# A change to a kernel

A Trainium2 kernel in Tile for eight cores. Each change is traced through the code before it is run; then its result is given, and at the end why.

## The inputs

From the reference program:

~~~python
kernel_name = 'mk_prb_d1_jaxref_r8_3d8673'
~~~

The reference program's inputs, by name, type and shape, before any split over the cores:

~~~text
L0_attn_x: bfloat16 [2, 1024, 256]
L0_attn_qkv_w: bfloat16 [16, 48]
L0_attn_conv_w0: bfloat16 [8, 1, 3, 3]
L0_attn_conv_b0: bfloat16 [8]
L0_attn_conv_w1: bfloat16 [8, 1, 3, 3]
L0_attn_conv_b1: bfloat16 [8]
L0_attn_proj_w: bfloat16 [16, 16]
L0_attn_proj_b: bfloat16 [16]
L0_attn_ln_w: bfloat16 [16]
L0_attn_ln_b: bfloat16 [16]
L0_ffn_gate_weight: bfloat16 [16, 256]
L0_ffn_e_score_correction_bias: bfloat16 [16]
L0_ffn_gate_proj: bfloat16 [16, 176, 256]
L0_ffn_up_proj: bfloat16 [16, 176, 256]
L0_ffn_down_proj: bfloat16 [16, 256, 176]
L0_ffn_shared_gate_w: bfloat16 [352, 256]
L0_ffn_shared_up_w: bfloat16 [352, 256]
L0_ffn_shared_down_w: bfloat16 [256, 352]
~~~

## The kernel

This version passes the check below. Lines that stand in the diff are not repeated here, as marked.

~~~python
# ... lines 1 to 3 stand in the diff
A = mybir.AluOpType
F = mybir.ActivationFunctionType
X = mybir.AxisListType.X
BF = mybir.dt.bfloat16
F32 = mybir.dt.float32
I32 = mybir.dt.int32
ALL = ("core_a", "core_b", "hbm")
def input_shard_spec():
    return {
        "L0_ffn_gate_proj": (ALL, None, None),
# ... lines 14 to 19 stand in the diff
    c["ident"] = np.eye(128)
    c["m8"] = (p[:, None] // 16 == np.arange(8)[None]).astype(float)
    c["mi"] = ((p[:, None] // 8) % 8 == np.arange(8)[None]).astype(float)
    c["ones"] = (p[:, None] // 8 == np.arange(16)[None]).astype(float)
    sh = np.zeros((128, 3, 8))
    for d in range(3):
# ... lines 26 to 55 stand in the diff
    def nosync(later, first):
        tc.add_manual_dep(
            later.ins,
            first.ins.name,
# ... lines 60 to 66 stand in the diff
            return pp.tile(list(shape), dt, name=name, tag="mm", bufs=5)
# ... lines 68 to 74 stand in the diff
        for k in gsrc:
# ... lines 76 to 86 stand in the diff
            SY.dma_start(
                out=dn[:, hh, 0:352].rearrange("p (e i) -> p e i", e=2),
                in_=ins["L0_ffn_down_proj"][:, hh * 128 : hh * 128 + 128, :].rearrange("e h i -> h e i"),
            )
        SY.dma_start(out=xf_[:], in_=xfv[pid // 4, pid % 4])
        for k, (e, s) in gsrc.items():
            SY.dma_start(out=wn[k][0:96, 2, :], in_=ef[k][256:352, :])
            SY.dma_start(out=wn[k][96:128, 2, :], in_=ins[s][bass.ds(pid * 32, 32), :])
        sd = ins["L0_ffn_shared_down_w"].rearrange("(hh p) i -> p hh i", p=128)
        SY.dma_start(out=dn[:, :, 352:384], in_=sd[:, :, bass.ds(pid * 32, 32)])
# ... lines 97 to 105 stand in the diff
        for i in range(2):
            G.dma_start(
                out=s17[8 * i : 8 * i + 8, 16:25],
                in_=ins[f"L0_attn_conv_w{i}"].rearrange("c o a b -> c (o a b)"),
            )
            G.dma_start(out=s17[8 * i : 8 * i + 8, 25:26], in_=ins[f"L0_attn_conv_b{i}"][:][:, None])
        gw = sb.tile([16, 256], BF, name="gw")
        G.dma_start(out=gw[:], in_=ins["L0_ffn_gate_weight"][:, :])
        rbias = sb.tile([128, 16], BF, name="rbias")
        G.dma_start(out=rbias[:], in_=ins["L0_ffn_e_score_correction_bias"][:][None, :].broadcast_to([128, 16]))
        tiny = C["tiny"].rearrange("p (a e) -> p a e", a=2)
        lnw = sb.tile([128, 16], BF, name="lnw")
# ... lines 118 to 233 stand in the diff
            for i, w in enumerate("gu"):
                for hh in range(2):
                    o = i * 256 + hh * 128
                    T.transpose(pk[:, o : o + 128], wn[w][:, k, hh * 128 : hh * 128 + 128], C["ident"])
# ... lines 238 to 277 stand in the diff
                    for j2 in range(2):
                        jp = jh * 2 + j2
                        T.matmul(
                            p1[:, j2, :],
                            kr[:, n, 2 * jp : 2 * jp + 2].rearrange("p a b c -> p (a b c)"),
                            xt[:, hh, :],
                            start=True,
# ... lines 285 to 333 stand in the diff
        G.tensor_copy(idf[:], C["ident"])
        pxf = psum("pxf", (128, 2, 256))
        for f in range(2):
            for hh in range(2):
                T.transpose(pxf[:, hh, f * 128 : f * 128 + 128], xnf[:, f, hh * 128 : hh * 128 + 128], idf[:])
        xtb = sb.tile([128, 2, 256], BF, name="xtb")
        xtf = sb.tile([128, 2, 256], F32, name="xtf")
        S.copy(xtb[:], pxf[:])
        V.tensor_copy(xtf[:], pxf[:])
        pgw = psum("pgw", (128, 2, 16), BF)
        for hh in range(2):
            T.transpose(pgw[:, hh, :], gw[:, hh * 128 : hh * 128 + 128], C["ident"][0:16, 0:16])
        gwt = sb.tile([128, 2, 16], F32, name="gwt")
        V.tensor_copy(gwt[:], pgw[:])
# ... lines 348 to 356 stand in the diff
        S.activation(sg[:], plg[:], F.Exp, scale=-1.0)
        V.tensor_scalar(sg[:], sg[:], 1.0, None, A.add)
        V.reciprocal(sg[:], sg[:])
        sc = small("scb")
        V.tensor_tensor(sc[:], sg[:], rbias[:, None, :].broadcast_to([128, 2, 16]), A.add)
        s4 = sc[:].rearrange("p f (g e) -> p (f g) e", e=4)
        m2 = small("m2", (128, 8, 2))
        a2 = small("a2", (128, 8, 2))
        V.tensor_tensor(m2[:], s4[:, :, 0:2], s4[:, :, 2:4], A.max)
        V.tensor_tensor(a2[:], s4[:, :, 0:2], s4[:, :, 2:4], A.add)
        gs = small("gs", (128, 8))
        g2 = small("g2", (128, 8))
        V.tensor_tensor(gs[:], m2[:, :, 0], m2[:, :, 1], A.add)
        V.tensor_tensor(g2[:], a2[:, :, 0], a2[:, :, 1], A.max)
        V.tensor_tensor(gs[:], gs[:], g2[:], A.max)
        gv = gs[:].rearrange("p (f g) -> p f g", f=2)
        h1 = small("h1", (128, 2, 2))
        h2 = small("h2", (128, 2, 2))
        V.tensor_tensor(h1[:], gv[:, :, 0:2], gv[:, :, 2:4], A.max)
        V.tensor_tensor(h2[:], gv[:, :, 0:2], gv[:, :, 2:4], A.min)
        t2 = small("t2", (128, 2))
        V.tensor_tensor(t2[:], h1[:, :, 0], h1[:, :, 1], A.min)
        t3 = small("t3", (128, 2))
        V.tensor_tensor(t3[:], h2[:, :, 0], h2[:, :, 1], A.max)
        V.tensor_tensor(t2[:], t2[:], t3[:], A.max)
        gm = small("gm", (128, 2, 4))
        V.tensor_tensor(gm[:], gv, t2[:, :, None].broadcast_to([128, 2, 4]), A.is_ge)
        gme = gm[:].rearrange("p f g -> p (f g)")[:, :, None].broadcast_to([128, 8, 4])
# ... lines 385 to 392 stand in the diff
        top = small("top", (128, 2, 8))
        for f in range(2):
            V.max(top[:, f, :], tmp[:, f, :])
        sel = small("sel")
        V.tensor_tensor(sel[:], tmp[:], top[:, :, 5:6].broadcast_to([128, 2, 16]), A.is_ge)
        V.tensor_tensor(sel[:], sel[:], sg[:], A.mult)
        den = small("den", (128, 2))
        V.tensor_reduce(den[:], sel[:], X, A.add)
        V.tensor_scalar(den[:], den[:], 1e-20, None, A.add)
        V.reciprocal(den[:], den[:])
        comb = small("comb")
        V.scalar_tensor_tensor(comb[:], sel[:], 2.5, den[:, :, None].broadcast_to([128, 2, 16]), A.mult, A.mult)
        pct = psum("pct", (16, 256))
# ... lines 406 to 412 stand in the diff
        cbe = cbdram[0:16, :].rearrange("(r e) t -> e r t", e=2)
        for k, parts in enumerate([[(0, 128, 0)], [(0, 48, 0), (48, 128, 1)], [(0, 96, 1), (96, 128, 2)]]):
# ... lines 415 to 431 stand in the diff
            else:
                nosync(m, first)
# ... lines 434 to 477 stand in the diff
        sq = sb.tile([128, 32, 16], F32, name="sq")
        S.activation(sq[:], attv, F.Square)
# ... lines 480 to 495 stand in the diff
            A.add,
        )
        SY.dma_start(out=zdram[:, :].rearrange("(a p) f -> p a f", p=128), in_=z[:].rearrange("p a c t -> p a (c t)"))
        gz = sb.tile([128, 2, 256], BF, name="gz")
        SY.dma_start(
            out=gz[:].rearrange("p s (v t) -> p (s v) t", v=16),
            in_=zdram[:, :].rearrange("(k sv) (c t) -> c k sv t", k=8, c=16),
        )
        hres = sb.tile([128, 2, 256], F32, name="hres")
        G.tensor_tensor(hres[:], gz[:], xf_[:], A.add)
        pl = psum("pl", (128, 640), BF)
        for i, w in enumerate("gu"):
            for hh in range(2):
                T.transpose(
                    pl[:, i * 192 + hh * 96 : i * 192 + hh * 96 + 96],
                    wn[w][0:96, 3, hh * 128 : hh * 128 + 128],
                    C["ident"][0:96, 0:96],
                )
        for hh in range(2):
            T.transpose(pl[0:96, 384 + hh * 128 : 512 + hh * 128], dn[:, hh, 384:480], C["ident"])
# ... lines 516 to 528 stand in the diff
                    for hh in range(2):
                        if k == "l":
# ... lines 531 to 564 stand in the diff
~~~

## The check

Each version is built for the chip and then run in the instruction-level simulator with its race detector on. The run must end, and the outputs must be finite and agree with the reference within bounds. A version can fail by a data race, a semaphore race, a deadlock, NaN or inf, wrong values, a read of memory that it has not written, or a refusal by the build. The simulator fills memory that was never written with NaN and refuses most reads of bytes that still belong to an earlier tile. Tile gives a tile its slot at its first write; tiles of one tag take their slots in the order in which the code first writes them, while other ready work may be reordered; a deadlock over slots is found when the kernel is built. The race detector takes semaphore waits and drains, with what follows from them, as order. Queue order serves between TensorE's matmuls and transposes, except in the row-tile case below; on another engine it does not order a compute instruction's write after an earlier compute instruction's read, whatever the distance. It also counts as data races, when nothing orders them, two engines on one PSUM bank and 32-partition quadrant, reads included; two matmuls from different row tiles of one tiling mode into one bank and quadrant; and two Pool instructions in which different Q7 cores both read or both write the same 16 partitions, the cores being counted from each operand's start partition. A wait on an engine's compute instruction covers its earlier compute instructions. Most reads of SBUF or PSUM bytes last written under another tensor's name are refused, padding included.

## Change 1, to the kernel above

~~~diff
--- before.py
+++ after.py
@@ -1,3 +1,4 @@
+import ml_dtypes
 import numpy as np
 import concourse.bass as bass
 from concourse import mybir
@@ -14,6 +15,12 @@
         "L0_ffn_up_proj": (ALL, None, None),
         "L0_ffn_down_proj": (ALL, None, None),
     }
+def _pack(c):
+    off, o = {}, 0
+    for k, v in c.items():
+        off[k] = (o, v.shape[1])
+        o += v.shape[1]
+    return np.concatenate(list(c.values()), 1).astype(ml_dtypes.bfloat16), off
 def _consts():
     p = np.arange(128)
     c = {}
@@ -26,30 +33,26 @@
         sh[:64, d, :] = (p[:64, None] // 8) == (np.arange(8)[None] + d - 1)
     c["sh"] = sh.reshape(128, 24)
     c["tiny"] = np.tile((np.arange(16) + 1.0) * 1e-30, (128, 2))
-    r16 = np.zeros((128, 128))
-    r16[:16] = p[None, :] % 16 == np.arange(16)[:, None]
-    c["r16"] = r16
-    r8a = np.zeros((128, 128))
-    r8a[:8] = p[None, :] % 8 == np.arange(8)[:, None]
-    r8b = np.zeros((128, 128))
-    r8b[8:16] = p[None, :] % 8 == np.arange(8)[:, None]
-    c["r8a"] = r8a
-    c["r8b"] = r8b
-    off, o = {}, 0
-    for k, v in c.items():
-        off[k] = (o, v.shape[1])
-        o += v.shape[1]
-    return np.concatenate(list(c.values()), 1).astype(np.float32), off
+    js, i_ = (p // 8) % 8, p % 8
+    rp = np.zeros((128, 4, 128))
+    for jp in range(4):
+        rp[:, jp, :] = (js[:, None] == 2 * jp + p[None] // 64) & (i_[:, None] == (p[None] // 8) % 8)
+    e = {"rep": rp.reshape(128, 512)}
+    d = {}
+    d["r16"] = (p[None, :] % 16 == np.arange(16)[:, None]).astype(float)
+    d["r8a"] = (p[None, :] % 8 == np.arange(16)[:, None]).astype(float)
+    d["r8b"] = (p[None, :] % 8 + 8 == np.arange(16)[:, None]).astype(float)
+    return _pack(c), _pack(d), _pack(e)
 def kernel(tc, ins, outs):
     nc = tc.nc
     V, S, G, T, SY = nc.vector, nc.scalar, nc.gpsimd, nc.tensor, nc.sync
     x = ins["L0_attn_x"]
     out = outs[0]
     GROUPS = [list(range(8))]
-    cnp, coff = _consts()
-    NC_ = cnp.shape[1]
-    import ml_dtypes
-    cdram = nc.inline_tensor(cnp.astype(ml_dtypes.bfloat16), name="kconsts")
+    (cnp, coff), (dnp, doff), (enp, _) = _consts()
+    cdram = nc.inline_tensor(cnp, name="kconsts")
+    ddram = nc.inline_tensor(dnp, name="kselect")
+    edram = nc.inline_tensor(enp, name="kreplicate")
     zdram = nc.dram_tensor("zperm", [256, 256], BF)
     cbdram = nc.dram_tensor("combt", [17, 256], BF)
     pid = nc.partition_id()
@@ -60,7 +63,7 @@
             mybir.DependencyInfo(mybir.DependencyClass.NoSync, mybir.DependencyReason.DATA),
             reason="bank opens first",
         )
-    with tc.sbuf_pool(name="sb", bufs=1) as sb, tc.sbuf_pool(name="wk", bufs=3) as wk, tc.psum_pool(
+    with tc.sbuf_pool(name="sb", bufs=1) as sb, tc.sbuf_pool(name="wk", bufs=4) as wk, tc.psum_pool(
         name="ps", bufs=1
     ) as pp:
         def psum(name, shape=(128, 512), dt=F32):
@@ -68,7 +71,7 @@
         xa = sb.tile([128, 2, 256], BF, name="xa")
         xf_ = sb.tile([128, 2, 256], BF, name="xf")
         xrows = x.rearrange("b h w -> (b h) w")
-        cst = sb.tile([128, NC_], BF, name="cst")
+        cst = sb.tile([128, cnp.shape[1]], BF, name="cst")
         C = {k: cst[:, o : o + n] for k, (o, n) in coff.items()}
         wn = {}
         gsrc = {"g": ("L0_ffn_gate_proj", "L0_ffn_shared_gate_w"), "u": ("L0_ffn_up_proj", "L0_ffn_shared_up_w")}
@@ -76,11 +79,11 @@
             wn[k] = sb.tile([128, 4, 256], BF, name=f"wn{k}")
         dn = sb.tile([128, 2, 480], BF, name="dn")
         ef = {k: ins[e].rearrange("e i h -> (e i) h") for k, (e, s) in gsrc.items()}
-        SY.dma_start(out=cst[:], in_=cdram[:, :])
         xav = xrows.rearrange("(b a k q r) w -> b q a k r w", b=2, a=2, k=4, q=4, r=32)
         xfv = xrows.rearrange("(b p q s) w -> b q p s w", b=2, p=128, q=4, s=2)
         for a in range(2):
-            SY.dma_start(out=xa[:, a, :], in_=xav[pid // 4, pid % 4, a])
+            S.dma_start(out=xa[:, a, :], in_=xav[pid // 4, pid % 4, a])
+        SY.dma_start(out=cst[:], in_=cdram[:, :])
         for k in gsrc:
             SY.dma_start(out=wn[k][:, 0:2, :], in_=ef[k][0:256, :].rearrange("(k p) h -> p k h", p=128))
         for hh in range(2):
@@ -97,9 +100,14 @@
         for k, (e, s) in gsrc.items():
             SY.dma_start(out=wn[k][0:96, 3, :], in_=ins[s][256:352, :])
         SY.dma_start(out=dn[:, :, 384:480], in_=sd[:, :, 256:352])
+        repc = sb.tile([128, 4, 128], BF, name="repc")
+        SY.dma_start(out=repc[:], in_=edram[:, :].rearrange("p (j m) -> p j m", j=4))
         s17 = sb.tile([17, 26], BF, name="s17")
         V.memset(s17[:], 1.0)
         wq = sb.tile([16, 48], BF, name="wq")
+        sel_ = sb.tile([16, dnp.shape[1]], BF, name="sel_")
+        D = {k: sel_[:, o : o + n] for k, (o, n) in doff.items()}
+        G.dma_start(out=sel_[:], in_=ddram[:, :])
         G.dma_start(out=wq[:], in_=ins["L0_attn_qkv_w"][:, :])
         G.dma_start(out=s17[0:16, 0:16], in_=ins["L0_attn_proj_w"][:, :])
         G.dma_start(out=s17[16:17, 0:16], in_=ins["L0_attn_proj_b"][:][None, :])
@@ -118,116 +126,9 @@
         G.dma_start(out=lnw[:], in_=ins["L0_attn_ln_w"][:][None, :].broadcast_to([128, 16]))
         lnb = sb.tile([128, 16], BF, name="lnb")
         G.dma_start(out=lnb[:], in_=ins["L0_attn_ln_b"][:][None, :].broadcast_to([128, 16]))
-        def rsqrt(v, shape, iters=3):
-            n = "rs%d" % nc_count()
-            yi = sb.tile(shape, I32, name=n + "i")
-            V.tensor_scalar(yi[:], v.bitcast(I32), 1, None, A.logical_shift_right)
-            V.tensor_scalar(yi[:], yi[:], -1.0, float(0x5F3759DF), A.mult, A.add)
-            y = yi[:].bitcast(F32)
-            t = sb.tile(shape, F32, name=n + "t")
-            yo = sb.tile(shape, F32, name=n + "y")
-            for i in range(iters):
-                V.tensor_tensor(t[:], y, y, A.mult)
-                V.scalar_tensor_tensor(t[:], t[:], -0.5, v, A.mult, A.mult)
-                V.scalar_tensor_tensor(yo[:], t[:], 1.5, y, A.add, A.mult)
-                y = yo[:]
-            return y
-        cnt = [0]
-        def nc_count():
-            cnt[0] += 1
-            return cnt[0]
-        def layernorm(src, dst, name):
-            st = sb.tile([128, 2, 6], F32, name=name + "st")
-            mv = sb.tile([128, 2, 2], F32, name=name + "mv")
-            for a in range(2):
-                V.bn_stats(st[:, a, :], src[:, a, :])
-            for a in range(2):
-                V.bn_aggr(mv[:, a, :], st[:, a, :])
-            ve = sb.tile([128, 2], F32, name=name + "ve")
-            V.tensor_scalar(ve[:], mv[:, :, 1], 1e-5, None, A.add)
-            r = rsqrt(ve[:], [128, 2])
-            for a in range(2):
-                V.tensor_scalar(dst[:, a, :], src[:, a, :], mv[:, a, 0:1], r[:, a : a + 1], A.subtract, A.mult)
-        xna = sb.tile([128, 2, 256], BF, name="xna")
-        layernorm(xa, xna, "la")
-        pt = psum("xtp", (128, 2, 256), BF)
-        for a in range(2):
-            for hh in range(2):
-                T.transpose(pt[:, hh, a * 128 : a * 128 + 128], xna[:, a, hh * 128 : hh * 128 + 128], C["ident"])
-        xt = sb.tile([128, 2, 256], BF, name="xt")
-        V.tensor_copy(xt[:], pt[:])
-        pw = psum("pw", (128, 48))
-        T.matmul(pw[:], C["r16"][0:16, :], wq[:], start=True, stop=True)
-        bd = sb.tile([128, 6, 8, 8], BF, name="bd")
-        m8 = C["m8"]
-        wrep = sb.tile([128, 48], BF, name="wrep")
-        S.copy(wrep[:], pw[:])
-        for gi in range(6):
-            V.tensor_tensor(
-                bd[:, gi, :, :],
-                m8[:, :, None].broadcast_to([128, 8, 8]),
-                wrep[:, gi * 8 : gi * 8 + 8][:, None, :].broadcast_to([128, 8, 8]),
-                A.mult,
-            )
-        dup = sb.tile([128, 2, 2, 64], BF, name="dup")
-        for br in range(2):
-            for jj in range(2):
-                G.tensor_copy(dup[:, br, jj, :], bd[:, br].rearrange("p t c -> p (t c)"))
-        kr = sb.tile([128, 2, 8, 8, 8], BF, name="kr")
-        for n, gi in ((0, 2), (1, 4)):
-            V.tensor_copy(kr[:, n], bd[:, gi][:, :, None, :].broadcast_to([128, 8, 8, 8]))
-        msum = sb.tile([17, 1], F32, name="msum")
-        V.tensor_reduce(msum[:], s17[:, 0:16], X, A.add)
-        V.tensor_scalar(msum[:], msum[:], 1.0 / 16, None, A.mult)
-        c17 = sb.tile([17, 25], BF, name="c17")
-        V.tensor_scalar(c17[:, 0:16], s17[:, 0:16], msum[:], None, A.subtract)
-        V.tensor_copy(c17[:, 16:25], s17[:, 16:25])
-        pj = psum("pj", (128, 2, 25))
-        T.matmul(pj[:, 0, :], C["r8a"][0:16, :], c17[0:16, :], start=True, stop=True)
-        T.matmul(pj[:, 1, :], C["r8b"][0:16, :], c17[0:16, :], start=True, stop=True)
-        pjs = sb.tile([128, 2, 25], F32, name="pjs")
-        S.copy(pjs[:], pj[:])
-        pb = sb.tile([128, 2, 8, 16], BF, name="pb")
-        for br in range(2):
-            V.tensor_tensor(
-                pb[:, br],
-                C["mi"][:, :, None].broadcast_to([128, 8, 16]),
-                pjs[:, br, 0:16][:, None, :].broadcast_to([128, 8, 16]),
-                A.mult,
-            )
-        tsh = sb.tile([64, 8], F32, name="tsh")
-        sh = C["sh"].rearrange("p (d i) -> p d i", d=3)
-        V.tensor_scalar(tsh[:], sh[0:64, 0, :], pjs[0:64, 0, 19:20], None, A.mult)
-        for d in (1, 2):
-            V.scalar_tensor_tensor(tsh[:], sh[0:64, d, :], pjs[0:64, 0, 19 + d : 20 + d], tsh[:], A.mult, A.add)
-        cr = sb.tile([64, 4, 128], BF, name="cr")
-        V.tensor_tensor(
-            cr[:, 3, :].rearrange("p (i c) -> p i c", i=8),
-            tsh[:, :, None].broadcast_to([64, 8, 16]),
-            pjs[0:64, 0, 0:16][:, None, :].broadcast_to([64, 8, 16]),
-            A.mult,
-        )
-        for d in range(3):
-            V.tensor_scalar(
-                cr[:, d, :], pb[0:64, 1].rearrange("p i c -> p (i c)"), pjs[0:64, 1, 17 + 3 * d : 18 + 3 * d], None, A.mult
-            )
-        pvt = psum("pvt", (64, 2, 128), BF)
-        for br in range(2):
-            T.transpose(pvt[:, br, :], bd[:, 4 + br].rearrange("p t c -> p (t c)"), C["ident"])
-        vt = sb.tile([64, 2, 128], BF, name="vt")
-        S.copy(vt[:], pvt[:])
-        pwc = psum("pwc", (128, 3, 128))
-        T.matmul(pwc[:, 0, :], vt[:, 1, :], cr[:, 0, :], start=True, stop=True)
-        T.matmul(pwc[:, 1, :], vt[:, 1, :], cr[:, 1, :], start=True, stop=False)
-        T.matmul(pwc[:, 1, :], vt[:, 0, :], cr[:, 3, :], start=False, stop=True)
-        T.matmul(pwc[:, 2, :], vt[:, 1, :], cr[:, 2, :], start=True, stop=True)
-        wc = sb.tile([128, 3, 128], BF, name="wc")
-        S.copy(wc[:], pwc[:])
-        cb = sb.tile([17, 128], BF, name="cb")
-        V.tensor_copy(cb[:], s17[:, 25:26].broadcast_to([17, 128]))
-        pbias = sb.tile([17, 16, 16], BF, name="pbias")
-        V.tensor_copy(pbias[:], c17[:, 0:16][:, None, :].broadcast_to([17, 16, 16]))
-        mine = sb.tile([128, 3, 768], BF, name="mine")
+        eps = sb.tile([128, 1], F32, name="eps")
+        V.memset(eps[:], 1e-5)
+        mine = [sb.tile([128, 768], BF, name=f"mine{k}") for k in range(3)]
         every = [sb.tile([128, 8, 768], BF, name=f"every{k}") for k in range(3)]
         for k in range(3):
             pk = psum(f"wt{k}", (128, 768), BF)
@@ -238,40 +139,87 @@
             for hh in range(2):
                 o = 512 + hh * 128
                 T.transpose(pk[:, o : o + 128], dn[:, hh, k * 128 : k * 128 + 128], C["ident"])
-            if k % 2:
-                V.tensor_copy(mine[:, k, :], pk[:])
-            else:
-                S.copy(mine[:, k, :], pk[:])
+            S.copy(mine[k][:], pk[:])
         with tc.collective(replica_groups=GROUPS, shared_outs=[e[:] for e in every], sems=3) as cc:
             for k in range(3):
                 inc = cc.remote_dma_broadcast_einops(
-                    every[k][:], mine[:, k, :], remote_sem=cc.sems[k], repeat="R p f -> S p R f"
+                    every[k][:], mine[k][:], remote_sem=cc.sems[k], repeat="R p f -> S p R f"
                 )
                 cc.wait_inc(cc.sems[k], inc, acquire=[every[k][:]])
+        def rsqrt(v, shape, name):
+            yi = sb.tile(shape, I32, name=name + "i")
+            V.tensor_scalar(yi[:], v.bitcast(I32), 1, None, A.logical_shift_right)
+            V.tensor_scalar(yi[:], yi[:], -1.0, float(0x5F3759DF), A.mult, A.add)
+            y = yi[:].bitcast(F32)
+            t = sb.tile(shape, F32, name=name + "t")
+            yo = sb.tile(shape, F32, name=name + "y")
+            for i in range(2):
+                V.tensor_tensor(t[:], y, y, A.mult)
+                V.scalar_tensor_tensor(t[:], t[:], -0.5, v, A.mult, A.mult)
+                V.scalar_tensor_tensor(yo[:], t[:], 1.5, y, A.add, A.mult)
+                y = yo[:]
+            return y
+        def layernorm(src, dst, name):
+            st = sb.tile([128, 2, 6], F32, name=name + "st")
+            mv = sb.tile([128, 2, 2], F32, name=name + "mv")
+            for a in range(2):
+                V.bn_stats(st[:, a, :], src[:, a, :])
+                V.bn_aggr(mv[:, a, :], st[:, a, :])
+            r = sb.tile([128, 2], F32, name=name + "r")
+            S.activation(r[:], mv[:, :, 1], F.Ln, bias=eps[:])
+            S.activation(r[:], r[:], F.Exp, scale=-0.5)
+            for a in range(2):
+                V.tensor_scalar(dst[:, a, :], src[:, a, :], mv[:, a, 0:1], r[:, a : a + 1], A.subtract, A.mult)
+        xna = sb.tile([128, 2, 256], BF, name="xna")
+        layernorm(xa, xna, "la")
+        pt = psum("xtp", (128, 2, 256), BF)
+        for a in range(2):
+            for hh in range(2):
+                T.transpose(pt[:, hh, a * 128 : a * 128 + 128], xna[:, a, hh * 128 : hh * 128 + 128], C["ident"])
+        xt = sb.tile([128, 2, 256], BF, name="xt")
+        V.tensor_copy(xt[:], pt[:])
+        pw = psum("pw", (128, 48))
+        T.matmul(pw[:], D["r16"], wq[:], start=True, stop=True)
+        bd = sb.tile([128, 6, 8, 8], BF, name="bd")
+        m8 = C["m8"]
+        wrep = sb.tile([128, 48], BF, name="wrep")
+        V.tensor_copy(wrep[:], pw[:])
+        for gi in (3, 1, 0, 2, 5, 4):
+            V.tensor_tensor(
+                bd[:, gi, :, :],
+                m8[:, :, None].broadcast_to([128, 8, 8]),
+                wrep[:, gi * 8 : gi * 8 + 8][:, None, :].broadcast_to([128, 8, 8]),
+                A.mult,
+            )
+        dup = sb.tile([128, 2, 2, 64], BF, name="dup")
+        for br in (1, 0):
+            V.tensor_copy(dup[:, br], bd[:, br].rearrange("p t c -> p (t c)")[:, None, :].broadcast_to([128, 2, 64]))
+        kr = sb.tile([128, 2, 8, 8, 8], BF, name="kr")
+        for n, gi in ((0, 2), (1, 4)):
+            V.tensor_copy(kr[:, n], bd[:, gi][:, :, None, :].broadcast_to([128, 8, 8, 8]))
         xp = xt[:].rearrange("p hh (g j jj w) -> p hh jj g j w", g=8, j=4, jj=2)
         qs = sb.tile([128, 2, 2, 256], BF, name="qs")
-        for br in range(2):
+        kv2 = sb.tile([128, 2, 2, 128], BF, name="kv2")
+        kv1 = sb.tile([128, 2, 2, 4, 256], BF, name="kv1")
+        def do_q(br):
             pq = psum(f"pq{br}", (128, 2, 256))
             for hh in range(2):
-                T.matmul(
-                    pq[:, hh, :], dup[:, br].rearrange("p a b -> p (a b)"), xt[:, hh, :], start=True, stop=True
-                )
+                T.matmul(pq[:, hh, :], dup[:, br].rearrange("p a b -> p (a b)"), xt[:, hh, :], start=True, stop=True)
             S.copy(qs[:, br], pq[:])
-        kv2 = sb.tile([128, 2, 2, 128], BF, name="kv2")
-        pkv = psum("pkv", (128, 2, 2, 128))
-        for n, gi in ((0, 3), (1, 5)):
-            for hh in range(2):
-                for jj in range(2):
-                    T.matmul(
-                        pkv[jj * 64 : jj * 64 + 64, n, hh, :],
-                        bd[:, gi].rearrange("p t c -> p (t c)"),
-                        xp[:, hh, jj],
-                        start=True,
-                        stop=True,
-                    )
-        S.copy(kv2[:], pkv[:])
-        kv1 = sb.tile([128, 2, 2, 4, 256], BF, name="kv1")
-        for n in range(2):
+        def do_kv2():
+            pkv = psum("pkv", (128, 2, 2, 128))
+            for n, gi in ((0, 3), (1, 5)):
+                for hh in range(2):
+                    for jj in range(2):
+                        T.matmul(
+                            pkv[jj * 64 : jj * 64 + 64, n, hh, :],
+                            bd[:, gi].rearrange("p t c -> p (t c)"),
+                            xp[:, hh, jj],
+                            start=True,
+                            stop=True,
+                        )
+            S.copy(kv2[:], pkv[:])
+        def do_kv1(n):
             for hh in range(2):
                 for jh in range(2):
                     p1 = psum(f"p1_{n}{hh}{jh}", (128, 2, 256))
@@ -285,49 +233,64 @@
                             stop=True,
                         )
                     S.copy(kv1[:, n, hh, jh * 2 : jh * 2 + 2, :], p1[:])
-        prod = [sb.tile([128, 2, 4, 256], BF, name=f"prod{br}") for br in range(2)]
-        def products(n, q, dst):
-            for br in range(2):
-                for hh in range(2):
-                    if br == 0:
-                        V.tensor_tensor(dst[br][:, hh], kv1[:, n, hh], q(br, hh, None), A.mult)
-                    else:
-                        for jp in range(4):
-                            o5 = dst[br][:, hh, jp].rearrange("p (g h w) -> p g h w", g=8, h=8)
-                            k5 = kv2[:, n, hh].rearrange("p (g j w) -> p g j w", g=8, j=4)[:, :, jp, :]
-                            V.tensor_tensor(
-                                o5, k5[:, :, None, :].broadcast_to([128, 8, 8, 4]), q(br, hh, jp), A.mult
-                            )
-        def qq(br, hh, jp):
-            if br == 0:
-                return qs[:, br, hh, :][:, None, :].broadcast_to([128, 4, 256])
-            return qs[:, br, hh, :].rearrange("p (g h w) -> p g h w", g=8, h=8)
-        products(0, qq, prod)
-        ps_s = pp.tile([128, 2, 2, 2, 8, 8], F32, name="ps_s", tag="sc", bufs=1)
-        for br in range(2):
+        prod0 = sb.tile([128, 2, 4, 256], BF, name="prod0")
+        prod1 = sb.tile([128, 4, 2, 256], BF, name="prod1")
+        prv0 = sb.tile([128, 2, 4, 256], BF, name="prv0")
+        prv1 = sb.tile([128, 4, 2, 256], BF, name="prv1")
+        prep0 = sb.tile([128, 2, 4, 256], BF, name="prep0")
+        prep1 = sb.tile([128, 4, 2, 256], BF, name="prep1")
+        def mul1(dst, n, jp, q):
+            V.tensor_tensor(
+                dst[:, jp].rearrange("p hh (g h w) -> p (hh g) h w", g=8, h=8),
+                kv2[:, n].rearrange("p hh (g j w) -> p (hh g) j w", g=8, j=4)[:, :, jp, :][:, :, None, :].broadcast_to(
+                    [128, 16, 8, 4]
+                ),
+                q.rearrange("p hh (g h w) -> p (hh g) h w", g=8, h=8),
+                A.mult,
+            )
+        do_kv2()
+        do_q(1)
+        for jp in range(4):
+            mul1(prod1, 0, jp, qs[:, 1])
+        do_q(0)
+        do_kv1(0)
+        for hh in range(2):
+            V.tensor_tensor(
+                prod0[:, hh], kv1[:, 0, hh], qs[:, 0, hh, :][:, None, :].broadcast_to([128, 4, 256]), A.mult
+            )
+        prb = []
+        for br in (1, 0):
+            ps_s = pp.tile([128, 2, 2, 8, 8], F32, name=f"ps_s{br}", tag="mm", bufs=5)
             for a in range(2):
                 for hh in range(2):
                     for jp in range(4):
+                        pr = prod0[:, hh, jp] if br == 0 else prod1[:, jp, hh]
                         T.matmul(
-                            ps_s[:, br, a, hh, 2 * jp : 2 * jp + 2, :].rearrange("p j i -> p (j i)"),
-                            prod[br][:, hh, jp, a * 128 : a * 128 + 128],
+                            ps_s[:, a, hh, 2 * jp : 2 * jp + 2, :].rearrange("p j i -> p (j i)"),
+                            pr[:, a * 128 : a * 128 + 128],
                             C["ones"],
                             start=True,
                             stop=True,
                         )
-        sv = ps_s[:].rearrange("p b a h j i -> p (b a h) j i")
-        mx = sb.tile([128, 8, 8], F32, name="mx")
-        V.tensor_reduce(mx[:], sv.rearrange("p x j i -> p x i j"), X, A.max)
-        ex = sb.tile([128, 8, 8, 8], F32, name="ex")
-        V.tensor_tensor(ex[:], sv, mx[:, :, None, :].broadcast_to([128, 8, 8, 8]), A.subtract)
-        S.activation(ex[:].rearrange("p a b c -> p (a b c)"), ex[:].rearrange("p a b c -> p (a b c)"), F.Exp, scale=float(8 ** -0.5))
-        sm = sb.tile([128, 8, 8], F32, name="sm")
-        V.tensor_reduce(sm[:], ex[:].rearrange("p x j i -> p x i j"), X, A.add)
-        V.reciprocal(sm[:], sm[:])
-        prb = sb.tile([128, 2, 2, 2, 8, 8], BF, name="prb")
-        V.tensor_tensor(
-            prb[:].rearrange("p b a h j i -> p (b a h) j i"), ex[:], sm[:, :, None, :].broadcast_to([128, 8, 8, 8]), A.mult
-        )
+            sv = ps_s[:].rearrange("p a h j i -> p (a h) j i")
+            mx = sb.tile([128, 4, 8], F32, name=f"mx{br}")
+            V.tensor_reduce(mx[:], sv.rearrange("p x j i -> p x i j"), X, A.max)
+            ex = sb.tile([128, 4, 8, 8], F32, name=f"ex{br}")
+            V.tensor_tensor(ex[:], sv, mx[:, :, None, :].broadcast_to([128, 4, 8, 8]), A.subtract)
+            eb = sb.tile([128, 4, 8, 8], BF, name=f"eb{br}")
+            S.activation(eb[:], ex[:], F.Exp, scale=float(8**-0.5))
+            sm = sb.tile([128, 4, 8], F32, name=f"sm{br}")
+            V.tensor_reduce(sm[:], eb[:].rearrange("p x j i -> p x i j"), X, A.add)
+            rb = sb.tile([128, 4, 8], F32, name=f"rb{br}")
+            V.reciprocal(rb[:], sm[:])
+            pr = sb.tile([128, 2, 2, 8, 8], BF, name=f"prb{br}")
+            V.tensor_tensor(
+                pr[:].rearrange("p a h j i -> p (a h) j i"),
+                eb[:],
+                rb[:, :, None, :].broadcast_to([128, 4, 8, 8]),
+                A.mult,
+            )
+            prb.insert(0, pr)
         xnf = sb.tile([128, 2, 256], F32, name="xnf")
         layernorm(xf_, xnf, "lf")
         idf = sb.tile([128, 128], F32, name="idf")
@@ -348,9 +311,7 @@
         plg = psum("plg", (128, 2, 16))
         for f in range(2):
             for hh in range(2):
-                T.matmul(
-                    plg[:, f, :], xtf[:, hh, f * 128 : f * 128 + 128], gwt[:, hh, :], start=hh == 0, stop=hh == 1
-                )
+                T.matmul(plg[:, f, :], xtf[:, hh, f * 128 : f * 128 + 128], gwt[:, hh, :], start=hh == 0, stop=hh == 1)
         def small(name, shape=(128, 2, 16)):
             return sb.tile(list(shape), F32, name=name)
         sg = small("sg")
@@ -385,8 +346,12 @@
         tmp = small("tmp")
         em = small("em")
         V.scalar_tensor_tensor(
-            em[:].rearrange("p f (g e) -> p (f g) e", e=4), gme, -1.0,
-            tiny.rearrange("p f (g e) -> p (f g) e", e=4), A.add, A.mult
+            em[:].rearrange("p f (g e) -> p (f g) e", e=4),
+            gme,
+            -1.0,
+            tiny.rearrange("p f (g e) -> p (f g) e", e=4),
+            A.add,
+            A.mult,
         )
         V.tensor_tensor(tmp[:].rearrange("p f (g e) -> p (f g) e", e=4), s4, gme, A.mult)
         V.tensor_tensor(tmp[:], tmp[:], em[:], A.add)
@@ -406,7 +371,7 @@
         for f in range(2):
             T.transpose(pct[:, f * 128 : f * 128 + 128], comb[:, f, :], idf[:])
         ct = sb.tile([17, 256], BF, name="ct")
-        V.memset(ct[:], 1.0)
+        G.memset(ct[:], 1.0)
         V.tensor_copy(ct[0:16, :], pct[:])
         SY.dma_start(out=cbdram[:, :], in_=ct[:])
         crep = [sb.tile([128, 8, 256], BF, name=f"crep{k}") for k in range(3)]
@@ -415,17 +380,73 @@
             for lo, hi, e in parts:
                 src = cbe[e : e + 1] if e < 2 else cbdram[16:17, :][:, None, :].broadcast_to([1, 8, 256])
                 SY.dma_start(out=crep[k][lo:hi], in_=src.broadcast_to([hi - lo, 8, 256]))
-        att = pp.tile([128, 2, 256], F32, name="att", tag="att", bufs=1)
+        msum = sb.tile([17, 1], F32, name="msum")
+        V.tensor_reduce(msum[:], s17[:, 0:16], X, A.add)
+        V.tensor_scalar(msum[:], msum[:], 1.0 / 16, None, A.mult)
+        c17 = sb.tile([17, 25], BF, name="c17")
+        V.tensor_scalar(c17[:, 0:16], s17[:, 0:16], msum[:], None, A.subtract)
+        V.tensor_copy(c17[:, 16:25], s17[:, 16:25])
+        pj = psum("pj", (128, 2, 25))
+        T.matmul(pj[:, 0, :], D["r8a"], c17[0:16, :], start=True, stop=True)
+        T.matmul(pj[:, 1, :], D["r8b"], c17[0:16, :], start=True, stop=True)
+        pjs = sb.tile([128, 2, 25], F32, name="pjs")
+        S.copy(pjs[:], pj[:])
+        pb = sb.tile([128, 2, 8, 16], BF, name="pb")
+        for br in range(2):
+            V.tensor_tensor(
+                pb[:, br],
+                C["mi"][:, :, None].broadcast_to([128, 8, 16]),
+                pjs[:, br, 0:16][:, None, :].broadcast_to([128, 8, 16]),
+                A.mult,
+            )
+        tsh = sb.tile([64, 8], F32, name="tsh")
+        sh = C["sh"].rearrange("p (d i) -> p d i", d=3)
+        V.tensor_scalar(tsh[:], sh[0:64, 0, :], pjs[0:64, 0, 19:20], None, A.mult)
+        for d in (1, 2):
+            V.scalar_tensor_tensor(tsh[:], sh[0:64, d, :], pjs[0:64, 0, 19 + d : 20 + d], tsh[:], A.mult, A.add)
+        cr = sb.tile([64, 4, 128], BF, name="cr")
+        V.tensor_tensor(
+            cr[:, 3, :].rearrange("p (i c) -> p i c", i=8),
+            tsh[:, :, None].broadcast_to([64, 8, 16]),
+            pjs[0:64, 0, 0:16][:, None, :].broadcast_to([64, 8, 16]),
+            A.mult,
+        )
+        for d in range(3):
+            V.tensor_scalar(
+                cr[:, d, :], pb[0:64, 1].rearrange("p i c -> p (i c)"), pjs[0:64, 1, 17 + 3 * d : 18 + 3 * d], None, A.mult
+            )
+        pvt = psum("pvt", (64, 2, 128), BF)
+        for br in range(2):
+            T.transpose(pvt[:, br, :], bd[:, 4 + br].rearrange("p t c -> p (t c)"), C["ident"])
+        vt = sb.tile([64, 2, 128], BF, name="vt")
+        S.copy(vt[:], pvt[:])
+        pwc = psum("pwc", (128, 3, 128))
+        T.matmul(pwc[:, 0, :], vt[:, 1, :], cr[:, 0, :], start=True, stop=True)
+        T.matmul(pwc[:, 1, :], vt[:, 1, :], cr[:, 1, :], start=True, stop=False)
+        T.matmul(pwc[:, 1, :], vt[:, 0, :], cr[:, 3, :], start=False, stop=True)
+        T.matmul(pwc[:, 2, :], vt[:, 1, :], cr[:, 2, :], start=True, stop=True)
+        wc = sb.tile([128, 3, 128], BF, name="wc")
+        S.copy(wc[:], pwc[:])
+        cb = sb.tile([17, 128], BF, name="cb")
+        V.tensor_copy(cb[:], s17[:, 25:26].broadcast_to([17, 128]))
+        pbias = sb.tile([17, 16, 16], BF, name="pbias")
+        V.tensor_copy(pbias[:], c17[:, 0:16][:, None, :].broadcast_to([17, 16, 16]))
+        do_kv1(1)
         xs = sb.tile([128, 2, 2, 256], BF, name="xs")
         xg = xt[:].rearrange("p hh (g r) -> p (hh g) r", g=8)
         G.memset(xs[:].rearrange("p a hh t -> p (a hh t)"), 0.0)
         G.tensor_copy(xs[:, 0].rearrange("p hh (g r) -> p (hh g) r", g=8)[:, :, 4:32], xg[:, :, 0:28])
         G.tensor_copy(xs[:, 1].rearrange("p hh (g r) -> p (hh g) r", g=8)[:, :, 0:28], xg[:, :, 4:32])
+        att = pp.tile([128, 2, 256], F32, name="att", tag="att", bufs=1)
         first = None
         for a in range(2):
             m = T.matmul(
-                att[:, a, :], cb[:], pbias[:].rearrange("p t c -> p (t c)"),
-                start=a == 0, stop=False, skip_group_check=True,
+                att[:, a, :],
+                cb[:],
+                pbias[:].rearrange("p t c -> p (t c)"),
+                start=a == 0,
+                stop=False,
+                skip_group_check=True,
             )
             if first is None:
                 first = m
@@ -434,44 +455,46 @@
             for hh in range(2):
                 o = att[:, a, hh * 128 : hh * 128 + 128]
                 for d, src in ((1, xt[:]), (0, xs[:, 0]), (2, xs[:, 1])):
-                    T.matmul(o, src[:, hh, a * 128 : a * 128 + 128], wc[:, d, :], start=False, stop=False, skip_group_check=True)
-        prod2 = [sb.tile([128, 2, 4, 256], BF, name=f"prodv{br}") for br in range(2)]
-        prep = [sb.tile([128, 2, 4, 256], BF, name=f"prep{br}") for br in range(2)]
-        pex = sb.tile([128, 2, 2, 2, 8, 8, 8], BF, name="pex")
-        V.tensor_copy(
-            pex[:].rearrange("p b a h j i c -> p (b a h j i) c"),
-            prb[:].rearrange("p b a h j i -> p (b a h j i)")[:, :, None].broadcast_to([128, 512, 8]),
-        )
-        for br in range(2):
-            for hh in range(2):
-                for jh in range(2):
-                    p2 = psum(f"p2_{br}{hh}{jh}", (128, 2, 256))
-                    for j2 in range(2):
-                        jp = jh * 2 + j2
-                        for a in range(2):
-                            T.matmul(
-                                p2[:, j2, a * 128 : a * 128 + 128],
-                                pex[:, br, a, hh, 2 * jp : 2 * jp + 2].rearrange("p j i c -> p (j i c)"),
-                                C["ident"],
-                                start=True,
-                                stop=True,
-                            )
-                    S.copy(prep[br][:, hh, jh * 2 : jh * 2 + 2, :], p2[:])
-        def qp(br, hh, jp):
-            if br == 0:
-                return prep[br][:, hh]
-            return prep[br][:, hh, jp].rearrange("p (g h w) -> p g h w", g=8, h=8)
-        products(1, qp, prod2)
-        for a in range(2):
-            for br in range(2):
+                    T.matmul(
+                        o, src[:, hh, a * 128 : a * 128 + 128], wc[:, d, :], start=False, stop=False, skip_group_check=True
+                    )
+        for br in (1, 0):
+            ptp = psum(f"ptp{br}", (128, 256), BF)
+            for a in range(2):
+                T.transpose(
+                    ptp[:, a * 128 : a * 128 + 128], prb[br][:, a].rearrange("p h j i -> p (h j i)"), C["ident"]
+                )
+            pts = sb.tile([128, 256], BF, name=f"pts{br}")
+            V.tensor_copy(pts[:], ptp[:])
+            for u in range(4):
+                p2 = psum(f"p2_{br}{u}", (128, 2, 256))
+                for v in range(2):
+                    jp, hh = (u, v) if br == 1 else ((u % 2) * 2 + v, u // 2)
+                    h = slice(hh * 64, hh * 64 + 64)
+                    T.matmul(p2[:, v, :], repc[h, jp, :], pts[h, :], start=True, stop=True)
+                if br == 1:
+                    S.copy(prep1[:, u], p2[:])
+                    mul1(prv1, 1, u, prep1[:, u])
+                else:
+                    hh, jh = u // 2, u % 2
+                    S.copy(prep0[:, hh, jh * 2 : jh * 2 + 2, :], p2[:])
+                    V.tensor_tensor(
+                        prv0[:, hh, jh * 2 : jh * 2 + 2, :],
+                        kv1[:, 1, hh, jh * 2 : jh * 2 + 2, :],
+                        prep0[:, hh, jh * 2 : jh * 2 + 2, :],
+                        A.mult,
+                    )
+        for br in (1, 0):
+            for a in range(2):
                 for hh in range(2):
                     for jp in range(4):
+                        pr = prv0[:, hh, jp] if br == 0 else prv1[:, jp, hh]
                         T.matmul(
                             att[:, a, hh * 128 : hh * 128 + 128],
-                            prod2[br][:, hh, jp, a * 128 : a * 128 + 128],
+                            pr[:, a * 128 : a * 128 + 128],
                             pb[:, br].rearrange("p i c -> p (i c)"),
                             start=False,
-                            stop=(br == 1 and jp == 3 and hh == 1),
+                            stop=(br == 0 and jp == 3 and hh == 1),
                             skip_group_check=True,
                         )
         attv = att[:].rearrange("p a (t c) -> p (a t) c", c=16)
@@ -480,16 +503,16 @@
         ss = sb.tile([128, 32], F32, name="ss")
         V.tensor_reduce(ss[:], sq[:], X, A.add)
         V.tensor_scalar(ss[:], ss[:], 1.0 / 16, 1e-5, A.mult, A.add)
-        rr = rsqrt(ss[:], [128, 32])
+        rr = rsqrt(ss[:], [128, 32], "rs")
         yn = sb.tile([128, 32, 16], F32, name="yn")
         V.tensor_tensor(yn[:], attv, rr[:, :, None].broadcast_to([128, 32, 16]), A.mult)
         xb_ = sb.tile([128, 32, 16], F32, name="xb")
         G.tensor_tensor(
             xb_[:], xna[:].rearrange("p a (t c) -> p (a t) c", c=16), lnb[:, None, :].broadcast_to([128, 32, 16]), A.add
         )
-        V.tensor_tensor(yn[:], yn[:], lnw[:, None, :].broadcast_to([128, 32, 16]), A.mult)
+        G.tensor_tensor(yn[:], yn[:], lnw[:, None, :].broadcast_to([128, 32, 16]), A.mult)
         z = sb.tile([128, 2, 16, 16], BF, name="z")
-        V.tensor_tensor(
+        G.tensor_tensor(
             z[:].rearrange("p a c t -> p a t c"),
             yn[:].rearrange("p (a t) c -> p a t c", a=2),
             xb_[:].rearrange("p (a t) c -> p a t c", a=2),
@@ -516,13 +539,27 @@
         wl = sb.tile([128, 640], BF, name="wl")
         V.tensor_copy(wl[:, 0:384], pl[:, 0:384])
         V.tensor_copy(wl[0:96, 384:640], pl[0:96, 384:640])
-        acc = pp.tile([128, 2, 256], F32, name="acc", tag="acc", bufs=1)
-        units = [("l", None)] + [(k, r) for k in range(3) for r in range(0, 8, 2)]
-        first = None
-        for ui, (k, r) in enumerate(units):
-            pg = psum(f"pg{ui}", (128, 2, 256))
-            pu = psum(f"pu{ui}", (128, 2, 256))
-            n = 1 if k == "l" else 2
+        acc = [pp.tile([128, 256], F32, name=f"acc{f}", tag=f"acc{f}", bufs=1) for f in range(2)]
+        began = [False, False]
+        units = [("l", 0, 1, 0, 256)]
+        units += [(k, r, 2, 0, 256) for k in range(2) for r in range(0, 8, 2)]
+        units += [(2, r, 4, f * 128, f * 128 + 128) for f in range(2) for r in (0, 4)]
+        res = [sb.tile([128, 256], BF, name=f"res{f}") for f in range(2)]
+        allr = [sb.tile([128, 8, 256], BF, name=f"allr{f}") for f in range(2)]
+        ov = out.rearrange("b (p q s) w -> s p b q w", q=4, s=2)
+        def finish(f):
+            V.tensor_tensor(res[f][:], acc[f][:], hres[:, f, :], A.add)
+            with tc.collective(replica_groups=GROUPS, shared_outs=[allr[f][:]], sems=1) as cc:
+                inc = cc.remote_dma_broadcast_einops(
+                    allr[f][:], res[f][:], remote_sem=cc.sems[0], repeat="R p f -> S p R f"
+                )
+                cc.wait_inc(cc.sems[0], inc, acquire=[allr[f][:]])
+            for b in range(2):
+                SY.dma_start(out=ov[f][:, b], in_=allr[f][:, b * 4 : b * 4 + 4, :])
+        for ui, (k, r, n, lo, hi) in enumerate(units):
+            w_ = hi - lo
+            pg = psum(f"pg{ui}", (128, n, w_))
+            pu = psum(f"pu{ui}", (128, n, w_))
             m = 96 if k == "l" else 128
             for i, dst in ((0, pg), (1, pu)):
                 for t in range(n):
@@ -531,34 +568,27 @@
                             w = wl[:, i * 192 + hh * 96 : i * 192 + hh * 96 + 96]
                         else:
                             w = every[k][:, r + t, i * 256 + hh * 128 : i * 256 + hh * 128 + 128]
-                        T.matmul(dst[0:m, t, :], w, xtb[:, hh, :], start=hh == 0, stop=hh == 1)
-            si = wk.tile([128, 2, 256], BF, name="si")
-            S.activation(si[0:m, 0:n], pg[0:m, 0:n], F.Silu)
-            it = wk.tile([128, 2, 256], BF, name="it")
-            V.tensor_tensor(it[0:m, 0:n], si[0:m, 0:n], pu[0:m, 0:n], A.mult)
+                        T.matmul(dst[0:m, t, :], w, xtb[:, hh, lo:hi], start=hh == 0, stop=hh == 1)
+            si = wk.tile([128, n, w_], BF, name=f"si{ui}", tag="si", bufs=4)
+            S.activation(si[0:m], pg[0:m], F.Silu)
+            it = wk.tile([128, n, w_], BF, name=f"it{ui}", tag="it", bufs=10)
+            V.tensor_tensor(it[0:m], si[0:m], pu[0:m], A.mult)
             if k != "l":
-                V.tensor_tensor(it[:], it[:], crep[k][:, r : r + 2, :], A.mult)
-            for t in range(n):
-                for f in range(2):
+                V.tensor_tensor(it[:], it[:], crep[k][:, r : r + n, lo:hi], A.mult)
+            for f in range(2):
+                if not (lo <= f * 128 < hi):
+                    continue
+                for t in range(n):
                     w = wl[0:96, 384:640] if k == "l" else every[k][:, r + t, 512:768]
-                    mm = T.matmul(
-                        acc[:, f, :], it[0:m, t, f * 128 : f * 128 + 128], w,
-                        start=first is None, stop=(ui == len(units) - 1 and t == n - 1), skip_group_check=True,
+                    last = k == 2 and r + t == 7
+                    T.matmul(
+                        acc[f][:],
+                        it[0:m, t, f * 128 - lo : f * 128 - lo + 128],
+                        w,
+                        start=not began[f],
+                        stop=last,
+                        skip_group_check=True,
                     )
-                    if first is None:
-                        first = mm
-                    elif ui == 0:
-                        nosync(mm, first)
-        res = sb.tile([128, 2, 256], BF, name="res")
-        V.tensor_tensor(res[:], acc[:], hres[:], A.add)
-        allr = sb.tile([128, 8, 512], BF, name="allr")
-        with tc.collective(replica_groups=GROUPS, shared_outs=[allr[:]], sems=1) as cc:
-            inc = cc.remote_dma_broadcast_einops(
-                allr[:], res[:].rearrange("p f w -> p (f w)"), remote_sem=cc.sems[0], repeat="R p f -> S p R f"
-            )
-            cc.wait_inc(cc.sems[0], inc, acquire=[allr[:]])
-        ov = out.rearrange("b (p qs) w -> p b (qs w)", qs=8)
-        for b in range(2):
-            (SY if b else S).dma_start(
-                out=ov[:, b, :], in_=allr[:, b * 4 : b * 4 + 4, :].rearrange("p q f -> p (q f)")
-            )
+                    began[f] = True
+            if k == 2 and r == 4:
+                finish(0 if lo == 0 else 1)
~~~

### Trace

**Step 1. Hunks in order.**
- Constants: `_pack` is added. `r16`, `r8a` and `r8b` become 16-row tables in `sel_` (`D`), and a new `rep` [128, 512] goes to `repc`.
- Pools: `wk` goes to `bufs=4`. The `xa` loads move to the S queue. `cst` is sized by `cnp`.
- The layernorm now uses `F.Ln` and `F.Exp` with the `eps` tile. `mine` is split into three tiles. The weight gather moves first.
- Attention: the work is split into `do_q`, `do_kv2`, `do_kv1` and `mul1`. The scores become one `ps_s{br}` per branch under tag `mm`, and tag `sc` goes.
- `ct` is set by `G.memset`. The block from `msum` to `pbias` moves down.
- Probabilities: `pex` with the identity is replaced by `ptp{br}`, `pts{br}`, and matmuls with `repc[h, jp, :]` into `p2_{br}{u}`.
- Post-norm: two multiplies move to G.
- FFN: there are two `acc{f}` banks, units with n of 1, 2 or 4, and `finish(f)` with a collective per half.

**Step 2. Constants.** `r16` is `p[None, :] % 16 == np.arange(16)[:, None]`, shape (16, 128), and `r8a` and `r8b` have the same shape. `r8b` puts a one where `p % 8 + 8` equals the row, so rows 8 to 15 select as before. `sel_` is [16, 384], and `G.dma_start(out=sel_[:], in_=ddram[:, :])` writes all of it. `repc` is wholly written from `edram`. `eps` is written by `V.memset`. Each new constant has a writer ahead of its reader.

**Step 3. PSUM space.** Before: `mm` 5, `sc` 1, `att` 1, `acc` 1, which is 8 banks. After: `mm` 5, `att` 1, `acc0` 1, `acc1` 1, again 8. `ps_s{br}` holds 2·2·8·8 = 256 fp32, or 1 KiB. `pg` with n=4 and w_=128 holds 512 fp32, exactly 2 KiB. Space is exact and sufficient.

**Step 4. Can the five `mm` slots deadlock?** First writes run `wt0..2`, `xtp`, `pw`, `pkv`, `pq1`, `pq0`, `p1_0..`, `ps_s1`, `ps_s0`, `pxf`, and so on. Each is read out before the code reaches five further tiles: `ps_s1` by the reduce and the subtract, `ptp1` by `V.tensor_copy(pts[:], ptp[:])`, and each `p2` by `S.copy`. `pg` and `pu` are live together, which is two slots. `it` has ten slots, and its reader, the matmul into `acc[f]`, lies within the same unit. No wait points forward.

**Step 5. Score order.** `prb` is filled for br=1, then br=0, with `prb.insert(0, pr)`. After the first trip the list is [pr1], and after the second [pr0, pr1]. So `prb[br]` is indexed correctly. `mul1` writes `prod1[:, jp]` as [16, 8, 4] after the merge of hh and g, and the operand shapes agree.

**Step 6. Does the new replication give the old values?** `pts` has partition hh·64 + j·8 + i. `rp` is one where j equals 2·jp + m//64 and i equals (m//8)%8. Output row m is therefore jj·64 + i·8 + c, the same order as the old `"p j i c -> p (j i c)"`. The arithmetic is right.

**Step 7. How do those matmuls sit in the array?** The lines are `h = slice(hh * 64, hh * 64 + 64)` and `T.matmul(p2[:, v, :], repc[h, jp, :], pts[h, :], start=True, stop=True)`. The contraction is 64 rows, starting at partition 0 for hh=0 and at 64 for hh=1. The Trainium skill's TensorE page takes the row position from where the operands start in SBUF. So hh=0 is the row tile at 0 and hh=1 the row tile at 64, in one 64-row mode.

First trip, br=1, u=0: `(u, v)` gives jp=0, hh=0 for v=0 and jp=0, hh=1 for v=1. The first writes `p2[:, 0, :]`, bytes 0 to 1023 of the bank on 128 partitions. The second writes `p2[:, 1, :]`, bytes 1024 to 2047 of the same bank, on the same four quadrants. Middle trip, u=2: jp=2 with hh 0 and then 1, the same picture. Last, u=3: likewise.

**Step 8. Does anything order the pair?** They are neighbours on TensorE, with no instruction of another engine between them. Both read the same `pts1` and the finished `repc`, and their columns are disjoint, so neither depends on the other. The only candidate is queue order. The skill's PSUM page says different row tiles may not access one bank at the same time, that software must synchronise them, and that measured pairs raise the collision error. The check likewise excepts row tiles from queue order. `S.copy(prep1[:, u], p2[:])` comes after both and separates nothing. The removed code used full 128-row operands `pex[...]` with `C["ident"]`, so it had a single row tile and no such pair.

**Step 9. The br=0 branch.** `(u % 2) * 2 + v, u // 2` keeps hh fixed within a `p2`: u=0 and 1 use hh=0, u=2 and 3 use hh=1. Each bank there sees one row tile, so the collision belongs to br=1 only.

**Step 10. FFN.** For f=0 the last unit is (2, 4, 4, 0, 128), where r+t reaches 7 and `stop` is set, and then `finish(0)` runs. f=1 follows in its own bank. `start=not began[f]` fires once per bank, on the "l" unit, and every later matmul overwrites the same region of `acc[f]`. The `crep[k][:, r : r + n, lo:hi]` slice is [128, 4, 128], matching `it`.

**Step 11. Output.** `ov[f][:, b]` is p, q, w with row 8p + 2q + s. `allr[f][:, b*4 : b*4+4]` is p, q, w by core. This agrees with `xfv`.

**Step 12. Weighing.** No build obstacle or slot cycle shows, and the values would be right. The one fault is the pair of row tiles at 0 and 64 that share a bank and quadrants in each `p2_1{u}`, with nothing between them. It is present on every schedule that issues the pair as written. The forecast is that the race detector reports a PSUM conflict at `p2_10`.

Verdict before the run: it fails with a data race (chance of passing: 5 in 100).

### Result

The version failed with a data race.

~~~text
concourse.bass_interp.WorkerRaceCondition: Worker process crashed during simulation: 1 (exit code 1), 2 (exit code 1), 4 (exit code 1), 7 (exit code 1)
Worker 1 raised bass_rust.PsumBankConflict: PSUM bank conflict (core 0): PE WRITE(p2_10_508) and the earlier PE WRITE(p2_10_508) both use PSUM bank 0, partitions 0-31, and nothing orders them: the earlier instruction is PE instruction #230 and engine PE is only synchronized with PE instructions through #228. PSUM collision: two Tensor Engine matmuls from different row tiles (stationary operands at SBUF partitions 0 and 64, tiling mode 64x128) write the same PSUM bank quadrant (partitions 0-127 and 0-127) without ordering. The PE array runs different row tiles of one tiling mode concurrently; o [cut]
Prior Instruction I-509 :  PE Matmult wait:S[DVE_88]>=86 out=[dt.float32@p2_10_508_set:[[512, 128], [1, 256]]] in=[dt.bfloat16@pts1_506_set:[[256, 64], [1, 256]], dt.bfloat16@repc_132_set:[[512, 64], [1, 128]]] start_tensor_calc=True stop_tensor_calc=True tile_size=(64, 128) tile_position=(0, 0) ldweights=False  layer=timed_kernel
Current Instruction I-510 :  PE Matmult out=[dt.float32@p2_10_508_set+256:[[512, 128], [1, 256]]] in=[dt.bfloat16@pts1_506_set+16384:[[256, 64], [1, 256]], dt.bfloat16@repc_132_set+32768:[[512, 64], [1, 128]]] start_tensor_calc=True stop_tensor_calc=True tile_size=(64, 128) tile_position=(64, 0) ldweights=False  update:S[PE_88]+=2 layer=timed_kernel
Prior Instruction Traceback:
File "kernel.py", line 474, in kernel
T.matmul(p2[:, v, :], repc[h, jp, :], pts[h, :], start=True, stop=True)
Current Instruction Traceback:
File "kernel.py", line 474, in tile_own_a0
~~~

## Trying a fix

Steps 7 and 8 already found this fault. The message's I-509 and I-510 are their v=0 and v=1 matmuls at `tile_position` (0, 0) and (64, 0), both writing `p2_10`. PE is synchronized only through #228, short of the earlier #230. Step 9 clears the other branch.

~~~diff
--- before.py
+++ after.py
@@ -470,10 +470,13 @@
                 p2 = psum(f"p2_{br}{u}", (128, 2, 256))
                 for v in range(2):
-                    jp, hh = (u, v) if br == 1 else ((u % 2) * 2 + v, u // 2)
+                    jp, hh = ((u // 2) * 2 + v, u % 2) if br == 1 else ((u % 2) * 2 + v, u // 2)
                     h = slice(hh * 64, hh * 64 + 64)
                     T.matmul(p2[:, v, :], repc[h, jp, :], pts[h, :], start=True, stop=True)
                 if br == 1:
-                    S.copy(prep1[:, u], p2[:])
-                    mul1(prv1, 1, u, prep1[:, u])
+                    hh, jh = u % 2, u // 2
+                    S.copy(prep1[:, jh * 2 : jh * 2 + 2, hh, :], p2[:])
+                    if hh == 1:
+                        for jp in (jh * 2, jh * 2 + 1):
+                            mul1(prv1, 1, jp, prep1[:, jp])
                 else:
                     hh, jh = u // 2, u % 2
~~~

Each `p2_1{u}` now has one `hh`, hence one row tile; reuse of its bank waits for `S.copy`. The eight (jp, hh) pairs are each written once, and `mul1` runs when both halves of its `jp` exist. Tile counts and PSUM space stay the same. The remaining risk lies past the old stop: two output collectives in `finish`, whose peers' counts might mix if they shared a semaphore. Nothing printed shows such sharing, so passing is more likely than not. Chance of passing: 72 in 100.

The patched version passed the check.

The run confirms the regrouping for the check, though not on a chip. It cures the fault: the two matmuls into each `p2_1{u}` are now on one row tile, so queue order serves between them, and reuse of its bank waits for `S.copy`. The first `mul1(prv1, ...)` now waits for two `p2` copies instead of one. The br=0 lines needed no mending. The pass also answers the forecast's doubt about the two collectives in `finish`, for the check.

## Why change 1 failed

The deciding rule is in the Trainium skill's PSUM page: different row tiles may not use one bank and quadrant at the same time, and software must keep them apart. Before the change, contraction over all 128 rows left no second row tile to run beside the first.

A chip would be harmed: the page measured such pairs raising `PSUM_COLLISION` at four or more fp32 columns per matmul, and these write 256.

The trace in hindsight. Steps 7 and 8 decided it. Step 9 holds too: for br=0, `u // 2` keeps hh fixed within one `p2`, and the patched version gives br=1 the same property.

Two false statements. Step 1 says that two multiplies move to G after the norm; one is the multiply by `lnw`, and the other, which writes `z`, is an add (`A.add`). Nothing later rests on it. Step 10 says "every later matmul overwrites the same region of `acc[f]`". The later ones have `start=not began[f]` equal to False and add to the partial sum. The conclusion about the bank is unaffected.

The patched version passes with the printed slot use, score order, FFN units and output view untouched. That settles, for the check, the doubts closed in steps 4, 5, 10 and 11.

To carry over. When a change slices a matmul's contraction to partitions 0–63 and 64–127, list which bank and quadrants each slice writes: two row tiles of one tiling mode in one bank and quadrant need a real order between them, even in neighbouring TensorE instructions on disjoint columns.
